# A change to a kernel

A Trainium2 kernel in raw Bass. Each change is traced through the code before it is run; then its result is given, and at the end why.

## The inputs

The reference program's inputs, by name, type and shape:

~~~text
x: float32 [16, 128, 256]
ctx_2048: float32 [16, 128, 256]
itok_BxS_0_1023: int32 [16, 128]
L0_attn_W_qkv: float32 [768, 256]
L0_attn_W_o: float32 [256, 256]
L0_xattn_W_kvc: float32 [256, 64]
L0_xattn_W_dq: float32 [256, 96]
L0_xattn_W_uq: float32 [96, 2048]
L0_xattn_W_qr: float32 [96, 1024]
L0_xattn_W_uk: float32 [64, 2048]
L0_xattn_W_kr: float32 [64, 64]
L0_xattn_W_uv: float32 [64, 2048]
L0_xattn_W_o: float32 [2048, 256]
L0_ffn_gate_w: float32 [16, 256]
L0_ffn_w_gate: float32 [16, 256, 176]
L0_ffn_w_up: float32 [16, 256, 176]
L0_ffn_w_down: float32 [16, 176, 256]
L0_ffn_sw_gate: float32 [256, 352]
L0_ffn_sw_up: float32 [256, 352]
L0_ffn_sw_down: float32 [352, 256]
~~~

## The kernel

This version passes the check below. Parts that the changes do not touch are left out, as marked.

~~~python
from contextlib import ExitStack
import numpy as np
import concourse.bass as bass
from concourse import mybir
ALU = mybir.AluOpType
ACT = mybir.ActivationFunctionType
AX = mybir.AxisListType
F32 = mybir.dt.float32
BF16 = mybir.dt.bfloat16
I32 = mybir.dt.int32
U32 = mybir.dt.uint32
P = 128
TILES, CM = 16, 256
CC = CM // P
H, HD = 16, 16
VW = 32
KVC, QC, R = 64, 96, 64
XHD = 128
LOOKBACK = 8
NEG = -1e30
E, TOPK, EI, CAP = 16, 4, 176, 128
SI = 352
SH = SI // 2
ROWW = CM + E + 1
NTOK = TILES * P
SCALE_A = HD ** -0.5
SCALE_B = float(np.float32(1.0) / np.sqrt(XHD + R).astype(np.float32))
RMS_EPS = 1.1920929e-07
LN_EPS = 1e-5
NOSLOT = 4096
D_RING = 4
def layer(nc, io, y_out):
    ctx = ExitStack()
    with ctx:
        def sb(name, shape, dt=F32):
            return ctx.enter_context(nc.sbuf_tensor(name, shape, dt))
        def sem(name):
            return ctx.enter_context(nc.semaphore(name))
        slots_dram = nc.dram_tensor("slots_dram", (E * CAP, ROWW), F32, kind="Internal").ap()
        y_dram = [nc.dram_tensor(f"y{n}_dram", (NTOK + P, CM), F32, kind="Internal").ap() for n in range(2)]
# ... lines 41 to 48 left out
        minus_half = sb("minus_half", [P, 2 * H])
# ... lines 50 to 147 left out
        e_act = sb("e_act", [P, 2, EI])
        e_mid = sb("e_mid", [P, 2, EI])
        e_midT = sb("e_midT", [EI // 2, 2, 2, P])
        e_out = sb("e_out", [P, 2, CM])
        uqT = score_b[:, 0:12, :].rearrange("p a b -> p (a b)").rearrange("p (h q) -> p h q", q=QC)
        ukT = prob_b[:, 0:8, :].rearrange("p a b -> p (a b)").rearrange("p (h q) -> p h q", q=KVC)
        uvT = prob_b[:, 8:16, :].rearrange("p a b -> p (a b)").rearrange("p (h q) -> p h q", q=KVC)
        wox_lo = prob_bT[:, :, :].rearrange("p a b -> p (a b)").rearrange("p (h o) -> p h o", o=CM)
        wox_hi = [q[:, :, :].rearrange("p a b -> p (a b)").rearrange("p (h o) -> p h o", o=CM) for q in (qq_e, qq_o)]
        empty_row = ex[:, 0, :]
        halves = [t[:, 8 * g:8 * g + 8, :].rearrange("p a b -> p (a b)")
                  for t in (score_b, prob_b, prob_bT, prob_a) for g in range(2)]
        fin_in = (halves[0:4], halves[4:8])
        fin_out = [t[:, :, :].rearrange("p a b -> p (a b)") for t in (qq_e, qq_o)] + [
            qr_cos[:, :, :].rearrange("p a b -> p (a b)"), qr_sin[:, :, :].rearrange("p a b -> p (a b)")]
        fin_mv = sb("fin_mv", [P, 4, 2])
        fin_stats = sb("fin_stats", [P, 4, 6])
        fin_var = sb("fin_var", [P, 4])
        fin_rstd = sb("fin_rstd", [P, 4])
        bank = [ctx.enter_context(nc.psum_tensor(f"bank{i}", [P, 512], F32)) for i in range(8)]
        SA, SB, SC = bank[0:4], bank[4:7], bank[7]
        const_in = sem("const_in")
        waited = sem("waited")
        wqkv_in, wlate_in = sem("wqkv_in"), sem("wlate_in")
        wqk_in, wvo_in = sem("wqk_in"), sem("wvo_in")
        zeros_out = sem("zeros_out")
        dve_setup = sem("dve_setup")
        pool_zeros = sem("pool_zeros")
        empty_in = sem("empty_in")
        wqk_psum = sem("wqk_psum")
        wqk_sb = sem("wqk_sb")
        wvo_psum = sem("wvo_psum")
        wvo_sb = sem("wvo_sb")
        xT_in, x_in_s, ctxT_in, seg_in = sem("xT_in"), sem("x_in_s"), sem("ctxT_in"), sem("seg_in")
        (chain_a_rope, chain_a_att, chain_a_norm, chain_b_latent, chain_b_mask, chain_b_max, chain_b_att,
         chain_b_norm, chain_c_top, chain_c_choose, chain_c_slot, chain_c_mid, chain_d_mid, chain_e_norm) = (
            sem(f"chain_{n}") for n in ("a_rope", "a_att", "a_norm", "b_latent", "b_mask", "b_max", "b_att",
                                        "b_norm", "c_top", "c_choose", "c_slot", "c_mid", "d_mid", "e_norm"))
        chain_a_rs, chain_a_rstd, chain_b_rstd, chain_e_rstd, chain_seen = (
            sem(f"chain_{n}") for n in ("a_rs", "a_rstd", "b_rstd", "e_rstd", "seen"))
        a_qk_psum = sem("a_qk_psum")
        a_qkv = sem("a_qkv")
# ... lines 190 to 238 left out
        c_logit = sem("c_logit")
# ... lines 240 to 243 left out
        c_slot = sem("c_slot")
# ... lines 245 to 247 left out
        c_mid = sem("c_mid")
# ... lines 249 to 263 left out
        e_var, e_rstd, e_done, final_out = sem("e_var"), sem("e_rstd"), sem("e_done"), sem("final_out")
        def at(eng, s, value):
            if not isinstance(value, int) or value > 0:
                eng.wait_ge(s, value)
        def link(eng, s, base):
            n = [0]
            def f(ins):
                n[0] += 1
                ins.then_inc(s, 1)
                eng.wait_ge(s, base + n[0])
            return f
        def two_ago(e, i, back):
            if isinstance(i, int):
                return e - 1
            return e - 1 if back <= 2 else e
        def alone(eng):
            eng.sem_inc(waited, 1)
        def earlier_pairs(i, k):
            return 2 * i + (k - 3) // 2
        def run_steps(step, eng):
            step(0, None, None)
            step(1, 0, None)
            step(2, 1, 0)
            with eng.Fori(3, TILES) as i:
                step(i, i - 1, i - 2)
            step(None, TILES - 1, TILES - 2)
            step(None, None, TILES - 1)
        def run_experts(step, eng):
            for k in range(D_RING):
                step(0, k)
            with eng.Fori(1, E // D_RING) as i:
                for k in range(D_RING):
                    step(i, k)
            for k in range(3):
                step(E // D_RING, k)
        def have(i, k, n):
            if isinstance(i, int):
                return 0 <= D_RING * i + k - n < E
            return True
        block = ctx.enter_context(nc.Block())
        @block.sync
        def _(eng):
            chunked = "(c p) n -> p c n"
            def load_xT(t):
                eng.dma_start(xT[:, :, :], io["xT"][bass.ds(t, 1), :, :].rearrange(
                    "b (c p) s -> p (b c) s", p=P)).then_inc(xT_in, 16)
            def load(dst, name, s):
                eng.dma_start(dst[:, :, :], io[name].rearrange(chunked, p=P)).then_inc(s, 16)
# ... lines 312 to 336 left out
            def load_expert(i, k):
                e = D_RING * i + k
                at(eng, d_gu_psum, e - D_RING + 1 if not isinstance(i, int) or i else 0)
                eng.dma_start(ew[:, k, :, :], io["ew"][bass.ds(e, 1), :, :].rearrange(
                    "e (c p) n -> p (e c) n", p=P)).then_inc(ew_in[k], 16)
            def load_slots(i, k):
                e = D_RING * i + k
                at(eng, d_copied, e - D_RING + 1 if not isinstance(i, int) or i else 0)
                at(eng, d_xT_psum, e - D_RING + 1 if not isinstance(i, int) or i else 0)
                eng.dma_start(ex[:, k, :], slots_dram[bass.ds(e * CAP, CAP), :]).then_inc(ex_in[k], 16)
            for k in range(D_RING):
                load_expert(0, k)
            def store_shared(t):
                eng.wait_ge(c_y, t + 1)
                eng.dma_start(y_dram[0][bass.ds(t * P, P), :], row[:, 0:CM]).then_inc(y_out_s, 16)
                eng.dma_start(y_dram[1][bass.ds(t * P, P), :], y_sb[:, :]).then_inc(y_out_s, 16)
# ... lines 353 to 382 left out
            for g in range(4):
                for n in range(2):
                    yv = y_dram[n][0:NTOK, :].rearrange(tokens, p=P, j=4)
                    eng.dma_start(fin_in[n][g], yv[g]).then_inc(yl_in[g], 16)
            for g in range(4):
                eng.wait_ge(e_done, g + 1)
                eng.dma_start(ov[g], fin_out[g]).then_inc(final_out, 16)
            eng.wait_ge(final_out, 16 * 4)
        @block.tensor
        def _(eng):
            def turn(out, in_):
                return eng.transpose(out, in_, ident[0:in_.shape[0], 0:in_.shape[0]])
# ... lines 395 to 400 left out
            def a_project_v(t):
                for c in range(CC):
                    mm = eng.matmul(SA[1][:, 0:CM], xT[:, c, :], wqkv[:, c, 2 * CM:3 * CM],
                                    start=c == 0, stop=c == CC - 1)
                mm.then_inc(a_qkv, 1)
            def a_turn(t):
                if isinstance(t, int) and t == 0:
                    eng.wait_ge(const_in, 16 * 10)
                eng.wait_ge(a_qk, t + 1)
                at(eng, a_attT, t)
                for s in range(2):
                    for g in range(4):
                        heads = qk_pad[:, H * s + 4 * g:H * s + 4 * g + 4, :].rearrange("p h d -> p (h d)")
                        mm = turn(SA[2 + s][:, P * g:P * g + P], heads)
                    mm.then_inc(a_tr, 1)
            def a_scores(t, g):
                if g == 0:
                    eng.wait_ge(a_qT, t + 1)
                    eng.wait_ge(a_kT, t + 1)
                    eng.wait_ge(a_v, t + 1)
                for j in range(4):
                    rows = slice(32 * j, 32 * j + HD)
                    mm = eng.matmul(SA[j][:, P * g:P * g + P], kT[rows, g, :], qT[rows, g, :],
                                    start=True, stop=True)
                mm.then_inc(a_score, 1)
# ... lines 426 to 432 left out
            def a_turn_raw(t):
                eng.wait_ge(a_raw, t + 1)
                for g in range(4):
                    mm = turn(SA[2][:, P * g:P * g + P], att_raw[:, g, :])
                mm.then_inc(a_raw_turned, 1)
            def a_turn_out(t):
                eng.wait_ge(a_att, t + 1)
                for c in range(CC):
                    mm = turn(SA[3][:, P * c:P * c + P], att_a[:, P * c:P * c + P])
                mm.then_inc(a_attT_psum, 1)
# ... lines 443 to 472 left out
            def b_queries(t, half):
                eng.wait_ge(b_qc, t + 1)
                for use, bk in enumerate((SB[1], SB[2], SB[0])):
# ... lines 476 to 481 left out
                    for j in range(4):
                        pair = slice(P * (4 * half + j), P * (4 * half + j) + P)
                        w = wqk[:, pair] if use == 2 else wqr[:, use, pair]
                        mm = eng.matmul(bk[:, P * j:P * j + P], w, qcT[:, :], start=True, stop=True)
                    mm.then_inc(b_q_psum, 1)
            def b_scores(t, g):
                if g % 2 == 0:
                    eng.wait_ge(b_rope, 4 * t + 2 + g)
                    eng.wait_ge(b_nope, 2 * t + 1 + g // 2)
                if g < 2:
                    eng.wait_ge(b_rot, 4 * t + 3 + g)
                elif g == 3:
                    eng.wait_ge(b_score, 4 * t + 1)
                for j in range(4):
                    h = 4 * g + j
                    qq, kk = (qq_e, kk_e) if h % 2 == 0 else (qq_o, kk_o)
                    mm = eng.matmul(SB[(1 + g) % 3][:, P * j:P * j + P], qq[:, h // 2, :], kk[:, :],
                                    start=True, stop=True)
                mm.then_inc(b_score_psum, 1)
# ... lines 501 to 508 left out
            def b_values(t, half):
                eng.wait_ge(b_pT, 4 * t + 2 + 2 * half)
                for odd in range(2):
                    heads = prob_bT[:, 8 * half + odd:8 * half + 8:2, :]
                    mm = eng.matmul(SB[half][KVC * odd:KVC * odd + KVC, :].rearrange("p (j q) -> p j q", q=P),
                                    v_b[:, :], heads, start=True, stop=True)
                mm.then_inc(b_av, 1)
            def b_out(t, half):
                eng.wait_ge(b_attT, 2 * t + half + 1)
                for j in range(4 * half, 4 * half + 4):
                    mm = eng.matmul(SB[0][:, 0:CM], att_bT[:, j, :], wvo[:, j, :],
                                    start=j == 0, stop=j == H // 2 - 1)
                if half == 1:
                    mm.then_inc(b_wo, 1)
            def c_turn(t):
                eng.wait_ge(b_x2, t + 1)
                at(eng, c_y, t)
                for c in range(CC):
                    mm = turn(SC[:, P * c:P * c + P], x2[:, P * c:P * c + P])
                mm.then_inc(c_xT_psum, 1)
            def c_router(t):
                eng.wait_ge(c_xT, t + 1)
                for c in range(CC):
                    mm = eng.matmul(SC[:, 0:E], x2T[:, c, :], wgate[:, c, :], start=c == 0, stop=c == CC - 1)
                mm.then_inc(c_logit_psum, 1)
            def c_up(t, half):
                if half == 0:
                    eng.wait_ge(c_logit, t + 1)
                else:
                    eng.wait_ge(c_mid, 2 * t + 1)
                for c in range(CC):
                    mm = eng.matmul(SC[:, 0:2 * SH], x2T[:, c, :], wsh[:, c, 2 * SH * half:2 * SH * (half + 1)],
                                    start=c == 0, stop=c == CC - 1)
                mm.then_inc(c_gu_psum, 1)
            def c_ranks(t):
                eng.wait_ge(c_chosen, t + 1)
                eng.wait_ge(c_mid, 2 * t + 2)
                eng.matmul(SC[:, 0:E], earlier[:, :], chosen_bf[:, :], start=True, stop=False)
                eng.matmul(SC[:, 0:E], ones_bf[:, :], seen_bf[:, :], start=False, stop=True).then_inc(c_rank, 1)
            def c_turn_mid(t):
                eng.wait_ge(c_slot, t + 1)
                for c in range(3):
                    n = min(P, SI - P * c)
                    mm = turn(SC[0:n, P * c:P * c + P], sh_mid[:, P * c:P * c + n])
                mm.then_inc(c_midT_psum, 1)
            def c_out(t):
                eng.wait_ge(c_midT, t + 1)
                for c in range(3):
                    n = min(P, SI - P * c)
                    mm = eng.matmul(SC[:, 0:CM], sh_midT[0:n, c, :], wshd[0:n, c, :], start=c == 0, stop=c == 2)
                mm.then_inc(c_down, 1)
            def multiply_wqk():
                eng.wait_ge(wqk_in, 16 * 2)
                for h in range(H):
                    mm = eng.matmul(bank[4 + h // 8][0:QC, KVC * (h % 8):KVC * (h % 8) + KVC], uqT[:, h, :],
                                    ukT[:, h, :], start=True, stop=True)
                    if h % 8 == 7:
                        mm.then_inc(wqk_psum, 1)
# ... lines 567 to 577 left out
            def step(a, b, c):
# ... lines 579 to 584 left out
                if b is None and c is None:
                    multiply_wqk()
                if b is not None:
                    b_latent(b)
                if c is not None:
                    c_turn(c)
                if b is not None:
                    b_queries(b, 0)
                if c is not None:
                    c_router(c)
                if b is not None:
                    b_queries(b, 1)
                    b_scores(b, 0)
                    b_scores(b, 1)
                if c is not None:
                    c_up(c, 0)
                if a is not None:
                    a_turn(a)
                if b is not None:
                    b_scores(b, 2)
                    b_scores(b, 3)
                if a is not None:
                    a_scores(a, 0)
                    a_scores(a, 1)
                if b is not None:
                    b_turn(b, 0)
                if a is not None:
                    a_scores(a, 2)
                    a_scores(a, 3)
                if b is None and c is None:
                    multiply_wvo()
                if b is not None:
                    b_turn(b, 1)
                if c is not None:
                    c_up(c, 1)
                if b is not None:
                    b_turn(b, 2)
                    b_turn(b, 3)
                if a is not None:
                    a_values(a)
                if b is not None:
                    b_values(b, 0)
                if a is not None:
                    a_turn_raw(a)
                if b is not None:
                    b_values(b, 1)
                if c is not None:
                    c_ranks(c)
                if a is not None:
                    a_turn_out(a)
                if b is not None:
                    b_out(b, 0)
                if a is not None:
                    a_out(a)
                if b is not None:
                    b_out(b, 1)
                if c is not None:
                    c_turn_mid(c)
                    c_out(c)
            eng.wait_ge(wqkv_in, 16)
            run_steps(step, eng)
            def expert(i, k):
                if have(i, k, 0):
                    e = D_RING * i + k
                    eng.wait_ge(ex_in[k], 16 * (i + 1))
                    at(eng, d_xT, two_ago(e, i, 0))
                    for c in range(CC):
                        mm = turn(bank[k % 2][:, P * c:P * c + P], ex[:, k, P * c:P * c + P])
                    mm.then_inc(d_xT_psum, 1)
                if have(i, k, 1):
                    e, s = D_RING * i + k - 1, (k - 1) % D_RING
                    eng.wait_ge(ew_in[s], 16 * (i + 1 if k >= 1 else i))
                    eng.wait_ge(d_xT, e + 1)
# ... lines 658 to 682 left out
        def _(eng):
            def a_value_copy(t):
                eng.wait_ge(a_qkv, t + 1)
                at(eng, a_av, t)
                eng.activation(v_a[:, :, 0:HD], SA[1][:, 0:CM].rearrange("p (h d) -> p h d", d=HD),
                               ACT.Copy).then_inc(a_v, 1)
            def a_q_copy(t):
                eng.wait_ge(a_tr, 2 * t + 1)
                at(eng, a_score, 4 * t)
                eng.activation(qT[:, :, :], SA[2][:, :].rearrange("p (g q) -> p g q", q=P),
                               ACT.Copy).then_inc(a_qT, 1)
            def a_k_copy(t):
                eng.wait_ge(a_tr, 2 * t + 2)
                at(eng, a_score, 4 * t)
                eng.activation(kT[:, :, :], SA[3][:, :].rearrange("p (g q) -> p g q", q=P),
                               ACT.Copy).then_inc(a_kT, 1)
            def a_raw_copy(t):
                eng.wait_ge(a_av, t + 1)
                at(eng, a_raw_turned, t)
                eng.activation(att_raw[:, :, :], SA[0][:, :].rearrange("p (g q) -> p g q", q=P),
                               ACT.Copy).then_inc(a_raw, 1)
            def a_exps(t):
                eng.wait_ge(a_score, 4 * t + 4)
                at(eng, a_av, t)
                for j in range(4):
                    eng.activation(prob_a[:, 4 * j:4 * j + 4, :], SA[j][:, :].rearrange("p (g q) -> p g q", q=P),
                                   ACT.Exp, scale=SCALE_A).then_inc(a_exp, 1)
            def a_att_copy(t):
                eng.wait_ge(a_attT_psum, t + 1)
                at(eng, a_wo, t)
                eng.activation(att_aT[:, :, :], SA[3][:, 0:CM].rearrange("p (c q) -> p c q", q=P),
                               ACT.Copy).then_inc(a_attT, 1)
# ... lines 715 to 727 left out
            def b_nope_copy(t, half):
                eng.wait_ge(b_q_psum, 6 * t + 3 * half + 3)
                at(eng, b_score_psum, 4 * t)
                src = SB[0][:, :].rearrange("p (j q) -> p j q", q=P)
                eng.activation(qq_e[0:KVC, 4 * half:4 * half + 4, :], src[0:KVC], ACT.Copy)
                eng.activation(qq_o[KVC:2 * KVC, 4 * half:4 * half + 4, :], src[KVC:2 * KVC],
                               ACT.Copy).then_inc(b_nope, 1)
            def b_exps(t, g):
                eng.wait_ge(b_score, 4 * t + g + 1)
                at(eng, b_pT_psum, 4 * t)
                for j in range(4):
                    h = 4 * g + j
                    ins = eng.activation(prob_b[:, h, :], score_b[:, h, :], ACT.Exp, bias=negmax_b[:, h:h + 1],
                                         accum_out=den_b[:, h:h + 1])
                ins.then_inc(b_prob, 1)
            def b_prob_copy(t, g):
                eng.wait_ge(b_pT_psum, 4 * t + g + 1)
                at(eng, b_av, 2 * t)
                eng.activation(prob_bT[:, 4 * g:4 * g + 4, :], SB[(2 + g) % 3][:, :].rearrange(
                    "p (j q) -> p j q", q=P), ACT.Copy).then_inc(b_pT, 1)
# ... lines 748 to 761 left out
            def c_router_exp(t):
                eng.wait_ge(c_logit, t + 1)
                eng.wait_ge(c_top, t + 1)
                eng.activation(gexp[:, :], logit[:, :], ACT.Exp, bias=neg_top[:, :],
                               accum_out=gsum[:, :]).then_inc(c_gexp, 1)
            def c_gate_exp(t, half):
                eng.wait_ge(c_gu_psum, 2 * t + half + 1)
                at(eng, c_mid, 2 * t)
                eng.activation(sh_exp[:, half, :], SC[:, 0:SH], ACT.Tanh, scale=0.5).then_inc(c_gexp2, 1)
            def c_mid_copy(t):
                eng.wait_ge(c_midT_psum, t + 1)
# ... lines 773 to 776 left out
            def copy_wqk():
                for b in range(2):
                    eng.wait_ge(wqk_psum, b + 1)
                    eng.activation(wqk[:, 512 * b:512 * b + 512], bank[4 + b][0:QC, :], ACT.Copy).then_inc(wqk_sb, 1)
# ... lines 781 to 791 left out
            def step(a, b, c):
                if b is not None:
                    b_input_copy(b)
                if a is not None:
                    a_value_copy(a)
                if b is None and c is None:
                    copy_wqk()
                if b is not None:
                    b_latent_copy(b)
                if c is not None:
                    c_input_copy(c)
                if b is not None:
                    b_nope_copy(b, 0)
                if c is not None:
                    c_router_exp(c)
                if b is not None:
                    b_nope_copy(b, 1)
                    b_exps(b, 0)
                if c is not None:
                    c_gate_exp(c, 0)
                if a is not None:
                    a_q_copy(a)
                    a_k_copy(a)
                if b is not None:
                    b_exps(b, 1)
                    b_exps(b, 2)
                    b_prob_copy(b, 0)
                    b_exps(b, 3)
                    b_prob_copy(b, 1)
                if a is not None:
                    a_exps(a)
                if b is not None:
                    b_prob_copy(b, 2)
                if c is not None:
                    c_gate_exp(c, 1)
                if b is not None:
                    b_prob_copy(b, 3)
                if b is None and c is None:
                    copy_wvo()
                if a is not None:
                    a_raw_copy(a)
                if b is not None:
                    b_att_copy(b, 0)
                    b_att_copy(b, 1)
                if a is not None:
# ... lines 837 to 846 left out
            def expert(i, k):
# ... lines 848 to 852 left out
                    eng.activation(exT[:, k % 2, :, :], bank[k % 2][:, 0:CM].rearrange("p (c q) -> p c q", q=P),
                                   ACT.Copy).then_inc(d_xT, 1)
                if have(i, k, 1):
                    e, s = D_RING * i + k - 1, (k - 1) % D_RING
                    eng.wait_ge(d_gu_psum, e + 1)
                    at(eng, d_mid, two_ago(e, i, 1 - k))
                    eng.activation(e_exp[:, s % 2, :], bank[2 + s % 2][:, 0:EI], ACT.Tanh, scale=0.5)\
                       .then_inc(d_exp, 1)
                if have(i, k, 2):
                    e, s = D_RING * i + k - 2, (k - 2) % D_RING
                    eng.wait_ge(d_midT_psum, e + 1)
                    at(eng, d_down, two_ago(e, i, 2 - k))
                    eng.activation(e_midT[:, s % 2, :, :], bank[4 + s % 2][0:EI // 2, 0:2 * P].rearrange(
                        "p (c q) -> p c q", q=P), ACT.Copy).then_inc(d_midT, 1)
            run_experts(expert, eng)
        @block.vector
        def _(eng):
            def a_rope(t):
                eng.wait_ge(a_qk_psum, t + 1)
                then = link(eng, chain_a_rope, 3 * t)
                pairs = "p (i two) -> p i two"
                eng.tensor_tensor(qk_cos[:, :], SA[0][:, :], cos_a[:, :], ALU.mult)
                src = SA[0][:, :].rearrange(pairs, two=2)
                dst = qk_sin[:, :].rearrange(pairs, two=2)
                tab = sin_a[:, :].rearrange(pairs, two=2)
                eng.tensor_tensor(dst[:, :, 0:1], src[:, :, 1:2], tab[:, :, 0:1], ALU.mult)
                then(eng.tensor_tensor(dst[:, :, 1:2], src[:, :, 0:1], tab[:, :, 1:2], ALU.mult))
                then(eng.tensor_tensor(qk_rot[:, :], qk_cos[:, :], qk_sin[:, :], ALU.add))
                then(eng.tensor_tensor(qk_sq[:, :], qk_rot[:, :], qk_rot[:, :], ALU.mult))
                at(eng, a_rs, t)
                eng.tensor_reduce(qk_ss[:, :], qk_sq[:, :].rearrange("p (i d) -> p i d", d=HD), AX.X, ALU.add)\
                   .then_inc(a_ss, 1)
            def a_scale(t):
                eng.wait_ge(a_rs, t + 1)
                at(eng, a_tr, 2 * t)
                eng.tensor_tensor(qk_pad[:, :, 0:HD], qk_rot[:, :].rearrange("p (i d) -> p i d", d=HD),
                                  qk_rs[:, :, None].to_broadcast([P, 2 * H, HD]), ALU.mult).then_inc(a_qk, 1)
            def a_normalise(t):
                eng.wait_ge(a_raw_turned, t + 1)
                then = link(eng, chain_a_att, t)
                heads = SA[2][:, :].rearrange("p (h d) -> p h d", d=VW)
                then(eng.reciprocal(rec_a[:, :, None], heads[:, :, HD:HD + 1]))
                at(eng, a_attT_psum, t)
                eng.tensor_tensor(att_a[:, :].rearrange("p (h d) -> p h d", d=HD), heads[:, :, 0:HD],
                                  rec_a[:, :, None].to_broadcast([P, H, HD]), ALU.mult).then_inc(a_att, 1)
            def norm(which, res, out, then, var_s, rstd_s, t, done_s):
                then(eng.bn_stats(stats[which][:, :], res[:, :]))
                alone(eng)
                eng.bn_aggr(mv[which][:, :], stats[which][:, :]).then_inc(var_s, 1)
                eng.wait_ge(rstd_s, t + 1)
                eng.tensor_scalar(out[:, :], res[:, :], mv[which][:, 0:1], rstd[which][:, :],
                                  ALU.subtract, ALU.mult).then_inc(done_s, 1)
            def a_residual(t):
                eng.wait_ge(a_wo, t + 1)
                eng.wait_ge(x_in_s, 16 * (t + 1))
                eng.tensor_tensor(res_a[:, :], SA[1][:, 0:CM], x_in[:, :], ALU.add).then_inc(a_res, 1)
                eng.wait_ge(a_res, t + 1)
                at(eng, b_keep, t)
                at(eng, b_in_psum, t)
                norm("a", res_a, x1, link(eng, chain_a_norm, t), a_var, a_rstd, t, a_x1)
            def b_rotate_keys(t):
                eng.wait_ge(b_qc, t + 1)
                at(eng, b_score_psum, 4 * t)
                then = link(eng, chain_b_latent, t)
                eng.tensor_tensor(kr_cos[:, :], SB[0][:, P:2 * P], cos_b[:, :], ALU.mult)
                then(eng.tensor_tensor(kr_sin[:, :], SB[0][:, 2 * P:3 * P], sin_b[:, :], ALU.mult))
                eng.tensor_tensor(kk_e[R:2 * R, :], kr_cos[R:2 * R, :], kr_sin[R:2 * R, :], ALU.add)
                eng.tensor_tensor(kk_o[0:R, :], kr_cos[0:R, :], kr_sin[0:R, :], ALU.add).then_inc(b_keys, 1)
            def b_rotate(t, half):
                at(eng, b_rope, 4 * t)
                for use, dst, tab, bk in ((0, qr_cos, cos_b, SB[1]), (1, qr_sin, sin_b, SB[2])):
                    eng.wait_ge(b_q_psum, 6 * t + 3 * half + use + 1)
                    eng.tensor_tensor(dst[:, half, :].rearrange("p (j q) -> p j q", q=P),
                                      bk[:, :].rearrange("p (j q) -> p j q", q=P),
                                      tab[:, None, :].to_broadcast([P, 4, P]), ALU.mult).then_inc(b_rot, 1)
            def b_rotate_add(t, half):
                eng.wait_ge(b_rot, 4 * t + 2 * half + 2)
                at(eng, b_score_psum, 4 * t)
                for dst, rows in ((qq_e, slice(R, 2 * R)), (qq_o, slice(0, R))):
                    eng.tensor_tensor(dst[rows, 4 * half:4 * half + 4, :].rearrange("p j q -> p (j q)"),
                                      qr_cos[rows, half, :], qr_sin[rows, half, :], ALU.add).then_inc(b_rope, 1)
            def b_window(t):
                eng.wait_ge(seg_in, 16 * (t + 1))
                at(eng, b_score, 4 * t)
                then = link(eng, chain_b_mask, 3 * t)
                then(eng.tensor_copy(seg_f[:, :], seg[:, :]))
                then(eng.tensor_scalar(mask_d[:, :], key_pos[:, :], seg_f[:, :], None, ALU.subtract))
                then(eng.tensor_scalar(mask_b[:, :], mask_d[:, :], 0.0, NEG, ALU.is_gt, ALU.mult))
                eng.tensor_scalar(mask_d[:, :], mask_d[:, :], -float(LOOKBACK), NEG, ALU.is_lt, ALU.mult)\
                   .then_inc(b_mask, 1)
                eng.wait_ge(b_mask, 2 * t + 1)
                eng.tensor_tensor(mask_b[:, :], mask_b[:, :], mask_d[:, :], ALU.add).then_inc(b_mask, 1)
                eng.wait_ge(b_mask, 2 * t + 2)
            def b_maxima(t, g):
                eng.wait_ge(b_score_psum, 4 * t + g + 1)
                at(eng, b_prob, 4 * t)
                then = link(eng, chain_b_max, 4 * t + g)
                alone(eng)
                for j in range(4):
                    h = 4 * g + j
                    ins = eng.tensor_tensor_reduce(score_b[:, h, :], SB[(1 + g) % 3][:, P * j:P * j + P],
                                                   mask_b[:, :], SCALE_B, -3.0e38, ALU.add, ALU.max,
                                                   max_b[:, h:h + 1])
                then(ins)
                eng.tensor_scalar(negmax_b[:, 4 * g:4 * g + 4], max_b[:, 4 * g:4 * g + 4], -1.0, None,
                                  ALU.mult).then_inc(b_score, 1)
            def b_weigh(t, g):
                eng.wait_ge(b_prob, 4 * t + g + 1)
                heads = slice(4 * g, 4 * g + 4)
                link(eng, chain_b_att, 4 * t + g)(eng.reciprocal(rec_b[:, heads], den_b[:, heads]))
                eng.tensor_tensor(prob_b[:, heads, :], prob_b[:, heads, :],
                                  rec_b[:, heads, None].to_broadcast([P, 4, P]), ALU.mult).then_inc(b_weights, 1)
            def b_residual(t):
                eng.wait_ge(b_wo, t + 1)
                eng.wait_ge(b_keep, t + 1)
                eng.tensor_tensor(res_b[:, :], SB[0][:, 0:CM], x1_keep[:, :], ALU.add).then_inc(b_res, 1)
                eng.wait_ge(b_res, t + 1)
                at(eng, c_row, t)
                at(eng, c_xT_psum, t)
                norm("b", res_b, x2, link(eng, chain_b_norm, t), b_var, b_rstd, t, b_x2)
            def c_logits(t):
                eng.wait_ge(c_logit_psum, t + 1)
                at(eng, c_gexp, t)
                eng.tensor_copy(logit[:, :], SC[:, 0:E]).then_inc(c_logit, 1)
                eng.wait_ge(c_logit, t + 1)
                eng.tensor_reduce(neg_top[:, :], logit[:, :], AX.X, ALU.max, negate=True).then_inc(c_top, 1)
            def c_choose(t):
                eng.wait_ge(c_gexp, t + 1)
                then = link(eng, chain_c_choose, 14 * t)
                then(eng.reciprocal(grec[:, :], gsum[:, :]))
                then(eng.tensor_scalar(gprob[:, :], gexp[:, :], grec[:, :], None, ALU.mult))
                alone(eng)
                then(eng.max(top8[:, :], gprob[:, :]))
                alone(eng)
                then(eng.max_index(top_no[:, :], top8[:, :], gprob[:, :]))
                then(eng.tensor_copy(top_nof[:, :], top_no[:, :]))
                then(eng.tensor_scalar(chosen[:, 0, :], expert_no[:, :], top_nof[:, 0:1], None, ALU.is_equal))
                for k in range(1, TOPK):
                    then(eng.scalar_tensor_tensor(chosen[:, k % 2, :], expert_no[:, :], top_nof[:, k:k + 1],
                                                  chosen[:, (k - 1) % 2, :], ALU.is_equal, ALU.add))
                mask = chosen[:, (TOPK - 1) % 2, :]
                at(eng, c_rank, t)
                eng.tensor_copy(chosen_bf[:, :], mask).then_inc(c_chosen, 1)
                then(eng.tensor_tensor(wsel[:, :], gprob[:, :], mask, ALU.mult))
                then(eng.tensor_reduce(wsum[:, 0:1], wsel[:, :], AX.X, ALU.add))
                then(eng.tensor_scalar(wsum[:, 1:2], wsum[:, 0:1], 1e-20, None, ALU.add))
                then(eng.reciprocal(wrec[:, :], wsum[:, 1:2]))
                at(eng, c_sent, 16 * TOPK * t)
                then(eng.tensor_scalar(row[:, CM:CM + E], wsel[:, :], wrec[:, :], None, ALU.mult))
                eng.tensor_scalar(row[:, ROWW - 1:ROWW].bitcast(I32), row[:, ROWW - 1:ROWW].bitcast(I32),
                                  float(P), None, ALU.add).then_inc(c_row, 1)
            def c_slots(t):
                eng.wait_ge(c_rank, t + 1)
                then = link(eng, chain_c_slot, 3 * t)
                eng.tensor_tensor(slot_u[:, :], slot_base[:, :], SC[:, 0:E], ALU.subtract)
                then(eng.scalar_tensor_tensor(slot_v[:, :], SC[:, 0:E], float(CAP), chosen[:, (TOPK - 1) % 2, :],
                                              ALU.is_lt, ALU.mult))
                eng.tensor_tensor(seen_bf[:, :], seen_bf[:, :], chosen_bf[:, :], ALU.add)
                then(eng.tensor_tensor(slot_s[:, :], slot_u[:, :], slot_v[:, :], ALU.mult))
                alone(eng)
                then(eng.max(slot8[:, :], slot_s[:, :]))
                at(eng, c_sent, 16 * TOPK * t)
                eng.tensor_scalar(slot_no[:, :], slot8[:, :], -1.0, float(NOSLOT), ALU.mult, ALU.add)\
                   .then_inc(c_slot, 1)
            def c_middle(t, half):
                eng.wait_ge(c_gexp2, 2 * t + half + 1)
                then = link(eng, chain_c_mid, 2 * t + half)
                then(eng.scalar_tensor_tensor(sh_act[:, half, :], sh_exp[:, half, :], 1.0, SC[:, 0:SH],
                                              ALU.add, ALU.mult))
                at(eng, c_midT_psum, t)
                eng.scalar_tensor_tensor(sh_mid[:, SH * half:SH * half + SH], sh_act[:, half, :], 0.5,
                                         SC[:, SH:2 * SH], ALU.mult, ALU.mult).then_inc(c_mid, 1)
            def c_result(t):
                eng.wait_ge(c_down, t + 1)
                at(eng, y_out_s, 32 * t)
                eng.tensor_copy(y_sb[:, :], SC[:, 0:CM]).then_inc(c_y, 1)
# ... lines 1029 to 1032 left out
            eng.memset(ones_bf[:, :], 1.0).then_inc(dve_setup, 1)
            eng.wait_ge(dve_setup, 4)
            eng.wait_ge(const_in, 16 * 10)
            def step(a, b, c):
                if a is not None:
                    a_rope(a)
                if b is not None:
                    b_rotate_keys(b)
                    b_window(b)
                    b_rotate(b, 0)
                if c is not None:
                    c_logits(c)
                if b is not None:
                    b_rotate_add(b, 0)
                    b_rotate(b, 1)
                    b_maxima(b, 0)
                if a is not None:
                    a_scale(a)
                if b is not None:
                    b_rotate_add(b, 1)
                    b_maxima(b, 1)
                if c is not None:
                    c_middle(c, 0)
                if b is not None:
                    b_weigh(b, 0)
                    b_maxima(b, 2)
                    b_weigh(b, 1)
                    b_maxima(b, 3)
                    b_weigh(b, 2)
                    b_weigh(b, 3)
                if c is not None:
                    c_choose(c)
                    c_middle(c, 1)
                if a is not None:
                    a_normalise(a)
                if c is not None:
                    c_slots(c)
                if a is not None:
                    a_residual(a)
                if b is not None:
                    b_residual(b)
                if c is not None:
                    c_result(c)
            run_steps(step, eng)
            def expert(i, k):
                if have(i, k, 1):
                    e, s = D_RING * i + k - 1, (k - 1) % D_RING
                    b = bank[2 + s % 2]
                    eng.wait_ge(d_exp, e + 1)
                    then = link(eng, chain_d_mid, e)
                    then(eng.scalar_tensor_tensor(e_act[:, s % 2, :], e_exp[:, s % 2, :], 1.0, b[:, 0:EI],
                                                  ALU.add, ALU.mult))
                    at(eng, d_midT_psum, two_ago(e, i, 1 - k))
                    eng.scalar_tensor_tensor(e_mid[:, s % 2, :], e_act[:, s % 2, :], 0.5, b[:, EI:2 * EI],
                                             ALU.mult, ALU.mult).then_inc(d_mid, 1)
                if have(i, k, 1):
                    e, s = D_RING * i + k - 1, (k - 1) % D_RING
# ... lines 1090 to 1092 left out
                    eng.tensor_copy(e_weight[:, s:s + 1], ex[:, s, bass.ds(e + CM, 1)]).then_inc(d_copied, 1)
                if have(i, k, 3):
                    e, s = D_RING * i + k - 3, (k - 3) % D_RING
                    eng.wait_ge(d_copied, e + 1)
                    eng.wait_ge(d_down, e + 1)
                    at(eng, d_added[s % 2], 16 * earlier_pairs(i, k))
                    eng.tensor_scalar(e_out[:, s % 2, :], bank[6 + s % 2][:, 0:CM], e_weight[:, s:s + 1],
                                      None, ALU.mult).then_inc(d_out, 1)
            run_experts(expert, eng)
            for g in range(4):
                eng.wait_ge(yl_in[g], 32)
                then = link(eng, chain_e_norm, 2 * g)
                fin = fin_in[0][g]
                then(eng.tensor_tensor(fin, fin, fin_in[1][g], ALU.add))
                for j in range(4):
                    ins = eng.bn_stats(fin_stats[:, j, :], fin[:, CM * j:CM * j + CM])
                then(ins)
                at(eng, e_done, g)
                for j in range(4):
                    ins = eng.bn_aggr(fin_mv[:, j, :], fin_stats[:, j, :])
                ins.then_inc(e_var, 1)
                eng.wait_ge(e_rstd, g + 1)
                for j in range(4):
                    ins = eng.tensor_scalar(fin_out[g][:, CM * j:CM * j + CM], fin[:, CM * j:CM * j + CM],
                                            fin_mv[:, j, 0:1], fin_rstd[:, j:j + 1], ALU.subtract, ALU.mult)
                ins.then_inc(e_done, 1)
        @block.gpsimd
        def _(eng):
            def root(var_ap, eps_tile, out, chain, base, done_s, eps, scale=None):
                alone(eng)
                if scale is None:
                    ins = eng.tensor_scalar(eps_tile, var_ap, eps, None, ALU.add)
                else:
                    ins = eng.tensor_scalar(eps_tile, var_ap, scale, eps, ALU.mult, ALU.add)
                link(eng, chain, base)(ins)
                n = eps_tile.shape[1]
                eng.tensor_tensor(out, eps_tile, minus_half[:, 0:n], ALU.pow).then_inc(done_s, 1)
            def b_copy(t):
                eng.wait_ge(a_x1, t + 1)
                at(eng, b_res, t)
                alone(eng)
                eng.tensor_copy(x1_keep[:, :], x1[:, :]).then_inc(b_keep, 1)
            def a_root(t):
                eng.wait_ge(a_ss, t + 1)
                at(eng, a_qk, t)
                root(qk_ss[:, :], qk_ms[:, :], qk_rs[:, :], chain_a_rs, t, a_rs, RMS_EPS, 1.0 / HD)
            def a_causal(t):
                for j in range(4):
                    eng.wait_ge(a_exp, 4 * t + j + 1)
                    alone(eng)
                    pj = prob_a[:, 4 * j:4 * j + 4, :]
                    eng.affine_select(out=pj, in_=pj, compare_op=ALU.is_ge, fill=zero, base=0,
                                      pattern=[[0, 4], [1, P]], channel_multiplier=-1).then_inc(a_masked, 1)
            def a_norm_root(t):
                eng.wait_ge(a_var, t + 1)
                at(eng, a_x1, t)
                root(mv["a"][:, 1:2], var_eps["a"][:, :], rstd["a"][:, :], chain_a_rstd, t, a_rstd, LN_EPS)
            def b_norm_root(t):
                eng.wait_ge(b_var, t + 1)
                at(eng, b_x2, t)
                root(mv["b"][:, 1:2], var_eps["b"][:, :], rstd["b"][:, :], chain_b_rstd, t, b_rstd, LN_EPS)
            def c_send(t):
                eng.wait_ge(c_slot, t + 1)
                eng.wait_ge(c_row, 2 * t + 2)
                if isinstance(t, int) and t == 0:
                    eng.wait_ge(zeros_out, 16 * (E + 2))
                alone(eng)
                for k in range(TOPK):
                    eng.indirect_dma_start(
                        out=slots_dram[:, :], out_offset=bass.IndirectOffsetOnAxis(ap=slot_no[:, k:k + 1], axis=0),
                        in_=row[:, :], in_offset=None, bounds_check=last_slot, oob_is_err=False)\
                       .then_inc(c_sent, 16)
            zero = eng.to_reg(0.0)
            last_slot, last_row = eng.to_reg(E * CAP - 1), eng.to_reg(NTOK + P - 1)
            eng.memset(ex[:, :, :], 0.0).then_inc(pool_zeros, 1)
            eng.memset(minus_half[:, :], -0.5).then_inc(pool_zeros, 1)
            eng.wait_ge(pool_zeros, 2)
            def step(a, b, c):
                if b is not None:
                    b_copy(b)
                if a is not None:
                    a_root(a)
                    a_causal(a)
                if c is not None:
                    c_send(c)
                if a is not None:
                    a_norm_root(a)
                if b is not None:
                    b_norm_root(b)
            run_steps(step, eng)
            def expert(i, k):
                if have(i, k, 3):
                    e, s = D_RING * i + k - 3, (k - 3) % D_RING
                    eng.wait_ge(d_out, e + 1)
                    at(eng, d_added[s % 2], 16 * earlier_pairs(i, k))
                    alone(eng)
                    eng.indirect_dma_start(
                        out=y_dram[s % 2][:, :],
                        out_offset=bass.IndirectOffsetOnAxis(ap=etok[:, s:s + 1], axis=0),
                        in_=e_out[:, s % 2, :], in_offset=None, bounds_check=last_row, oob_is_err=True,
                        compute_op=ALU.add).then_inc(d_added[s % 2], 16)
            eng.wait_ge(y_out_s, 32 * TILES)
            run_experts(expert, eng)
            for g in range(4):
                eng.wait_ge(e_var, g + 1)
                root(fin_mv[:, :, 1], fin_var[:, :], fin_rstd[:, :], chain_e_rstd, g, e_rstd, LN_EPS)
def _tables():
    pos = np.arange(P, dtype=np.float32)
    inv_a = (1.0 / np.float32(10000.0) ** (np.arange(0, HD, 2, dtype=np.float32) / np.float32(HD))).astype(np.float32)
    ang_a = np.repeat(pos[:, None] * inv_a[None, :], 2, axis=1)
    sign_a = np.tile(np.array([-1, 1], np.float32), HD // 2)
    half = R // 2
    inv_b = (1.0 / np.float32(10000.0) ** (np.arange(half, dtype=np.float32) / np.float32(half))).astype(np.float32)
    ang_b = np.tile((pos[:, None] * inv_b[None, :]).T, (4, 1))
    sign_b = np.tile(np.repeat(np.array([-1, 1], np.float32), half), 2)[:, None]
    p = np.arange(P)
    return {
        "ident": np.eye(P, dtype=np.float32),
        "cos_a": np.tile(np.cos(ang_a), (1, 2 * H)).astype(np.float32),
        "sin_a": np.tile(np.sin(ang_a) * sign_a, (1, 2 * H)).astype(np.float32),
        "cos_b": np.cos(ang_b).astype(np.float32),
        "sin_b": (np.sin(ang_b) * sign_b).astype(np.float32),
        "key_pos": np.tile(p.astype(np.float32), (P, 1)),
        "slot_base": np.tile((NOSLOT - CAP * np.arange(E)).astype(np.float32), (P, 1)),
        "expert_no": np.tile(np.arange(E, dtype=np.float32), (P, 1)),
        "earlier": (p[:, None] < p[None, :]).astype(mybir.dt.np(BF16)),
        "token_no": (p - P).astype(np.int32)[:, None],
        "empty_no": (NTOK + p).astype(np.int32)[:, None],
    }
def _layouts(i):
    T = np.ascontiguousarray
# ... lines 1224 to 1249 left out
def kernel(**inputs):
# ... lines 1251 to 1254 left out
    for name, a in {**_layouts({k: np.asarray(v) for k, v in inputs.items()}), **_tables()}.items():
        arrays[f"in_{name}"] = a
        io[name] = nc.dram_tensor(f"in_{name}", a.shape, mybir.dt.from_np(a.dtype), kind="ExternalInput").ap()
    y = nc.dram_tensor("out_y", (TILES, P, CM), F32, kind="ExternalOutput").ap()
# ... lines 1259 to 1262 left out
~~~

## The check

Each version is built for the chip and then run in the instruction-level simulator with its race detector on. The run must end, and the outputs must be finite and agree with the reference within bounds. A version can fail by a data race, a semaphore race, a deadlock, NaN or inf, wrong values, a read of memory that it has not written, or a refusal by the build. The simulator fills memory that was never written with NaN and refuses most reads of bytes that still belong to an earlier tile. The race detector takes semaphore waits and drains, with what follows from them, as order. Queue order serves between TensorE's matmuls and transposes, except in the row-tile case below; on another engine it does not order a compute instruction's write after an earlier compute instruction's read, whatever the distance. It also counts as data races, when nothing orders them, two engines on one PSUM bank and 32-partition quadrant, reads included; two matmuls from different row tiles of one tiling mode into one bank and quadrant; and two Pool instructions in which different Q7 cores both read or both write the same 16 partitions, the cores being counted from each operand's start partition. A wait on an engine's compute instruction covers its earlier compute instructions. Most reads of SBUF or PSUM bytes last written under another tensor's name are refused, padding included.

## Change 1, to the kernel above

~~~diff
--- before.py
+++ after.py
@@ -160,10 +160,12 @@
         fin_in = (halves[0:4], halves[4:8])
         fin_out = [t[:, :, :].rearrange("p a b -> p (a b)") for t in (qq_e, qq_o)] + [
             qr_cos[:, :, :].rearrange("p a b -> p (a b)"), qr_sin[:, :, :].rearrange("p a b -> p (a b)")]
-        fin_mv = sb("fin_mv", [P, 4, 2])
-        fin_stats = sb("fin_stats", [P, 4, 6])
-        fin_var = sb("fin_var", [P, 4])
-        fin_rstd = sb("fin_rstd", [P, 4])
+        fin_mv = sb("fin_mv", [P, 4, 4, 2])
+        fin_stats = sb("fin_stats", [P, 4, 4, 6])
+        fin_neg = sb("fin_neg", [P, 4, 4])
+        fin_var = sb("fin_var", [P, 4, 4])
+        fin_rstd = sb("fin_rstd", [P, 4, 4])
+        fin_bias = sb("fin_bias", [P, 4, 4])
         bank = [ctx.enter_context(nc.psum_tensor(f"bank{i}", [P, 512], F32)) for i in range(8)]
         SA, SB, SC = bank[0:4], bank[4:7], bank[7]
         const_in = sem("const_in")
@@ -533,7 +535,7 @@
                 mm.then_inc(c_logit_psum, 1)
             def c_up(t, half):
                 if half == 0:
-                    eng.wait_ge(c_logit, t + 1)
+                    eng.wait_ge(c_slot, t + 1)
                 else:
                     eng.wait_ge(c_mid, 2 * t + 1)
                 for c in range(CC):
@@ -542,11 +544,11 @@
                 mm.then_inc(c_gu_psum, 1)
             def c_ranks(t):
                 eng.wait_ge(c_chosen, t + 1)
-                eng.wait_ge(c_mid, 2 * t + 2)
+                eng.wait_ge(c_logit, t + 1)
                 eng.matmul(SC[:, 0:E], earlier[:, :], chosen_bf[:, :], start=True, stop=False)
                 eng.matmul(SC[:, 0:E], ones_bf[:, :], seen_bf[:, :], start=False, stop=True).then_inc(c_rank, 1)
             def c_turn_mid(t):
-                eng.wait_ge(c_slot, t + 1)
+                eng.wait_ge(c_mid, 2 * t + 2)
                 for c in range(3):
                     n = min(P, SI - P * c)
                     mm = turn(SC[0:n, P * c:P * c + P], sh_mid[:, P * c:P * c + n])
@@ -597,12 +599,14 @@
                     b_scores(b, 0)
                     b_scores(b, 1)
                 if c is not None:
-                    c_up(c, 0)
+                    c_ranks(c)
                 if a is not None:
                     a_turn(a)
                 if b is not None:
                     b_scores(b, 2)
                     b_scores(b, 3)
+                if c is not None:
+                    c_up(c, 0)
                 if a is not None:
                     a_scores(a, 0)
                     a_scores(a, 1)
@@ -629,7 +633,7 @@
                 if b is not None:
                     b_values(b, 1)
                 if c is not None:
-                    c_ranks(c)
+                    c_turn_mid(c)
                 if a is not None:
                     a_turn_out(a)
                 if b is not None:
@@ -639,7 +643,6 @@
                 if b is not None:
                     b_out(b, 1)
                 if c is not None:
-                    c_turn_mid(c)
                     c_out(c)
             eng.wait_ge(wqkv_in, 16)
             run_steps(step, eng)
@@ -807,14 +810,15 @@
                 if b is not None:
                     b_nope_copy(b, 1)
                     b_exps(b, 0)
-                if c is not None:
-                    c_gate_exp(c, 0)
                 if a is not None:
                     a_q_copy(a)
                     a_k_copy(a)
                 if b is not None:
                     b_exps(b, 1)
                     b_exps(b, 2)
+                if c is not None:
+                    c_gate_exp(c, 0)
+                if b is not None:
                     b_prob_copy(b, 0)
                     b_exps(b, 3)
                     b_prob_copy(b, 1)
@@ -865,6 +869,13 @@
                     eng.activation(e_midT[:, s % 2, :, :], bank[4 + s % 2][0:EI // 2, 0:2 * P].rearrange(
                         "p (c q) -> p c q", q=P), ACT.Copy).then_inc(d_midT, 1)
             run_experts(expert, eng)
+            for g in range(4):
+                eng.wait_ge(e_rstd, g + 1)
+                for j in range(4):
+                    cols = slice(CM * j, CM * j + CM)
+                    ins = eng.activation(fin_out[g][:, cols], fin_in[0][g][:, cols], ACT.Identity,
+                                         bias=fin_bias[:, g, j:j + 1], scale=fin_rstd[:, g, j:j + 1])
+                ins.then_inc(e_done, 1)
         @block.vector
         def _(eng):
             def a_rope(t):
@@ -1045,6 +1056,9 @@
                 if b is not None:
                     b_rotate_add(b, 0)
                     b_rotate(b, 1)
+                if c is not None:
+                    c_choose(c)
+                if b is not None:
                     b_maxima(b, 0)
                 if a is not None:
                     a_scale(a)
@@ -1052,22 +1066,21 @@
                     b_rotate_add(b, 1)
                     b_maxima(b, 1)
                 if c is not None:
-                    c_middle(c, 0)
+                    c_slots(c)
                 if b is not None:
                     b_weigh(b, 0)
                     b_maxima(b, 2)
                     b_weigh(b, 1)
+                if c is not None:
+                    c_middle(c, 0)
+                if b is not None:
                     b_maxima(b, 3)
                     b_weigh(b, 2)
                     b_weigh(b, 3)
                 if c is not None:
-                    c_choose(c)
                     c_middle(c, 1)
                 if a is not None:
                     a_normalise(a)
-                if c is not None:
-                    c_slots(c)
-                if a is not None:
                     a_residual(a)
                 if b is not None:
                     b_residual(b)
@@ -1105,17 +1118,11 @@
                 fin = fin_in[0][g]
                 then(eng.tensor_tensor(fin, fin, fin_in[1][g], ALU.add))
                 for j in range(4):
-                    ins = eng.bn_stats(fin_stats[:, j, :], fin[:, CM * j:CM * j + CM])
+                    ins = eng.bn_stats(fin_stats[:, g, j, :], fin[:, CM * j:CM * j + CM])
                 then(ins)
-                at(eng, e_done, g)
                 for j in range(4):
-                    ins = eng.bn_aggr(fin_mv[:, j, :], fin_stats[:, j, :])
+                    ins = eng.bn_aggr(fin_mv[:, g, j, :], fin_stats[:, g, j, :])
                 ins.then_inc(e_var, 1)
-                eng.wait_ge(e_rstd, g + 1)
-                for j in range(4):
-                    ins = eng.tensor_scalar(fin_out[g][:, CM * j:CM * j + CM], fin[:, CM * j:CM * j + CM],
-                                            fin_mv[:, j, 0:1], fin_rstd[:, j:j + 1], ALU.subtract, ALU.mult)
-                ins.then_inc(e_done, 1)
         @block.gpsimd
         def _(eng):
             def root(var_ap, eps_tile, out, chain, base, done_s, eps, scale=None):
@@ -1172,10 +1179,10 @@
                     b_copy(b)
                 if a is not None:
                     a_root(a)
+                if c is not None:
+                    c_send(c)
+                if a is not None:
                     a_causal(a)
-                if c is not None:
-                    c_send(c)
-                if a is not None:
                     a_norm_root(a)
                 if b is not None:
                     b_norm_root(b)
@@ -1195,7 +1202,11 @@
             run_experts(expert, eng)
             for g in range(4):
                 eng.wait_ge(e_var, g + 1)
-                root(fin_mv[:, :, 1], fin_var[:, :], fin_rstd[:, :], chain_e_rstd, g, e_rstd, LN_EPS)
+                then = link(eng, chain_e_rstd, 2 * g)
+                eng.tensor_scalar(fin_neg[:, g, :], fin_mv[:, g, :, 0], -1.0, None, ALU.mult)
+                then(eng.tensor_scalar(fin_var[:, g, :], fin_mv[:, g, :, 1], LN_EPS, None, ALU.add))
+                then(eng.tensor_tensor(fin_rstd[:, g, :], fin_var[:, g, :], minus_half[:, 0:4], ALU.pow))
+                eng.tensor_tensor(fin_bias[:, g, :], fin_neg[:, g, :], fin_rstd[:, g, :], ALU.mult).then_inc(e_rstd, 1)
 def _tables():
     pos = np.arange(P, dtype=np.float32)
     inv_a = (1.0 / np.float32(10000.0) ** (np.arange(0, HD, 2, dtype=np.float32) / np.float32(HD))).astype(np.float32)
~~~

### Trace

1. Hunks in order.
- `fin_mv`, `fin_stats`, `fin_var`, `fin_rstd` gain a group axis; `fin_neg`, `fin_bias` are new SBUF.
- `c_up(t, 0)` waits `c_slot` instead of `c_logit`; `c_ranks` waits `c_logit` instead of `c_mid`; `c_turn_mid` waits `c_mid` 2t+2 instead of `c_slot`. All write SC (bank 7).
- TensorE order: `c_ranks` after `b_scores(b, 1)`, `c_up(c, 0)` after `b_scores(b, 3)`, `c_turn_mid` where `c_ranks` stood.
- ScalarE: `c_gate_exp(c, 0)` moves behind `b_exps(b, 2)`; a final loop with `ACT.Identity` increments `e_done`.
- VectorE: `c_choose` before `b_maxima(b, 0)`, `c_slots` after `b_maxima(b, 1)`, `c_middle(c, 0)` after `b_weigh(b, 1)`; final loop loses its output and two waits.
- Pool: `c_send` before `a_causal`; final loop writes `fin_neg`, `fin_var`, `fin_rstd`, `fin_bias`, with chain base 2g.

2. Does every user of SC still follow the previous one? For tile t: `c_turn` waits `c_y` t. ScalarE's copy leads to `c_xT`, on which `c_router` waits. VectorE's `tensor_copy(logit, SC[:, 0:E]).then_inc(c_logit, 1)` is the reader, and `c_ranks` waits `c_logit` t+1 besides `c_chosen`. `c_slots` waits `c_rank` t+1 and reads SC twice; its last instruction increments `c_slot`, covering both reads, and `c_up(t, 0)` waits it. Then `c_gu_psum` 2t+1, tanh, `c_gexp2`, `c_middle`, `c_mid` 2t+1, `c_up(t, 1)`; next `c_mid` 2t+2 and `c_turn_mid`; `c_midT`, `c_out`, `c_down`, `c_y`. Each handover of the bank has a wait. The old wait of `c_up` on `c_logit` is implied, since `c_slot` lies behind it.

3. Are rank operands current? `c_ranks(t)` reads `chosen_bf`, incremented by `c_chosen`, and `seen_bf`, last added by `c_slots(t-1)` earlier on VectorE, which a wait on `c_chosen` covers. The add in `c_slots(t)` follows `c_rank` t+1, so TensorE has finished reading. `chosen_bf` is rewritten only after `at(eng, c_rank, t)`. The link counts still match: `c_choose` has 9 + 5 = 14 links, `c_slots` has 3. The start=True matmul resets the bank's bits, and nothing else accumulates there at the time. Ranks are the same values as before.

4. Can the new orders lock up? Middle trip, a=5, b=4, c=3. VectorE reaches `c_choose(3)` after `b_rotate(4, 1)`, needing `c_gexp` from `c_router_exp`, whose producer `c_logits` comes earlier, as does `b_nope_copy(4, 0)` on ScalarE. TensorE reaches `c_ranks(3)` after `b_scores(4, 1)`, which need only `b_rotate_add(4, 0)`, `b_rotate(4, 1)` and `b_nope`. `b_maxima(4, 0)` and `(4, 1)` need those two score groups, already issued. Between them `a_scale` needs `a_root(5)`, which stands before `c_send` on Pool. So `c_slots(3)` runs and `c_up(3, 0)` is released.

5. Continued: `b_scores(4, 2)` needs `b_rope` 20, from `b_rotate_add(4, 1)`, ahead of `c_slots`; `b_scores(4, 3)` needs `b_score` 17. `b_weigh(4, 1)` needs `b_exps(4, 1)`, behind `a_q_copy`; that waits `a_turn(5)`, which precedes `b_scores(4, 2)`. `c_middle(3, 0)` needs `c_gate_exp(3, 0)`, behind `b_exps(4, 2)`, which needs `b_maxima(4, 2)`, earlier on VectorE. `b_maxima(4, 3)` then feeds `b_exps(4, 3)`, after that tanh. `c_up(3, 1)` gets `c_mid` 7. Progress holds; `b_turn`'s waits are left out.

6. Does the moved `c_turn_mid` block? It needs `c_mid` 8 from `c_middle(3, 1)`, which follows `b_weigh(4, 3)`; that needs `b_exps(4, 3)` only. Its tanh stands behind `b_prob_copy(4, 2)`, fed by a transpose issued after `c_up(3, 1)`. `a_turn_out` then waits `a_att` from `a_normalise`, after `c_middle(3, 1)` and fed by `a_turn_raw`, already issued. First trips with c None skip these calls. The last, `step(None, None, 15)`, leaves the plain chain of step 2.

7. Pool: `c_send(3)` waits `c_slot` 4 and `c_row` 8. One `c_row` increment is in `c_choose`; the other is on an omitted line and is not guessed at. `a_causal(5)` now waits behind `c_send`, but `c_slots` needs no masked probability, so the wait ends. `slot_no` and `row` are still guarded by `c_sent`, 64 per tile.

8. Final loop, producers. VectorE adds the two halves, links, runs four `bn_stats`, links, four `bn_aggr`, then `e_var`. The dropped `at(eng, e_done, g)` protected reused `fin_mv`; now `[:, g, j, :]` gives each group its own bytes, so VectorE may run ahead to `e_var` 4.

9. Pool, g=0: `fin_neg` and `fin_var` are written, the latter linked at chain 1, a wait that covers `fin_neg` too. `pow` writes `fin_rstd`, linked at 2. The product reads `fin_neg` and `fin_rstd`. For g=3 the base is 6, counts 7 and 8. Is one Q7 core reading another's output a danger, as the Trainium skill's GPSIMD page warns for consecutive Pool instructions? All operands start at partition 0 and the links wait anyway. Shapes are all [128, 4]; `minus_half[:, 0:4]` was filled and waited on through `pool_zeros`.

10. The missing `alone` before the Pool `tensor_scalar`: a `tensor_tensor` after a link's wait carries none either, and the old VectorE `bn_aggr` stood directly behind a wait. `alone` only increments `waited`; no data order depends on it.

11. ScalarE: the Trainium skill's ScalarE page gives func(scale * in + bias) with [128,1] pointer operands, so Identity yields x·rstd − mean·rstd, the old result. `e_rstd` g+1 comes from Pool's last instruction, behind `e_var`, so `fin`, `fin_bias` and `fin_rstd` are complete. `fin_out` reuses `qq_e`, `qq_o`, `qr_cos`, `qr_sin`: their earlier TensorE and VectorE readers lie behind `d_midT_psum` and `e_var`. The sync queue waits `e_done` g+1, which now has ScalarE as its only incrementer, after all four columns.

12. Space grows by 608 bytes per partition, too little to matter.

13. Weighing: no fault is found on the printed lines. The riskiest new access is `c_up(t, 0)` overwriting ranks in SC, closed by `eng.wait_ge(c_slot, t + 1)`. Omitted bodies, chiefly the other `c_row` increment, leave some doubt. The forecast is that the version passes.

Verdict before the run: it passes the check (chance of passing: 88 in 100).

### Result

The version passed the check.

## Why change 1 passed

A near version deadlocked:

~~~text
DeadlockException: Deadlock detected!
simulate(): machine quiescent with 15 timeline(s) still parked — deadlock:
  Core 0: ACT waits for DVE, DVE waits for ACT.
  The program has branches, so an instruction said to be still to come may never run.
  Core 0: ACT is stuck at I-1468 (EventSemaphore, just before kernel.py:743): b_score (Sem172) is 7 and must be >= 8. DVE I-2204 (TensorScalarPtr, kernel.py:967) would add 1, but comes 11 instructions after I-2193, where DVE is stuck; 8 more instructions would add to it.
[cut]
~~~

From that version to this one:

~~~diff
--- before.py
+++ after.py
@@ -817,9 +817,10 @@
                     b_exps(b, 1)
                     b_exps(b, 2)
+                if c is not None:
+                    c_gate_exp(c, 0)
+                if b is not None:
                     b_prob_copy(b, 0)
                     b_exps(b, 3)
                     b_prob_copy(b, 1)
-                if c is not None:
-                    c_gate_exp(c, 0)
                 if a is not None:
                     a_exps(a)
~~~

The easiest place to break was the two-way handover between ScalarE and VectorE. VectorE now runs `c_middle(c, 0)` before `b_maxima(b, 3)`, and `c_middle` waits `c_gexp2` 2t + 1, which `c_gate_exp(c, 0)` raises. ScalarE's `b_exps(b, 3)` waits `b_score` 4t + 4, which `b_maxima(b, 3)` raises. The tanh must therefore stand ahead of `b_exps(b, 3)`, and it does: `c_gate_exp(c, 0)` follows `b_exps(b, 2)` directly, and of VectorE that needs only `b_maxima(b, 2)`, which stands earlier there than `c_middle(c, 0)`.

The near version put the tanh after `b_exps(b, 3)` and `b_prob_copy(b, 1)`. Its message has ACT parked with `b_score` 7 needing 8: 4·1 + 3 + 1, so `b_exps(1, 3)` in `step(2, 1, 0)`, where c is 0 for the first time. DVE stands 11 instructions ahead of the one that would raise it, likely at the `c_gexp2` wait of `c_middle(0, 0)`; that part of the message is cut. Each queue held the instruction the other needed.

SC stays ordered because the new waits follow the new order: `c_logit` before `c_ranks`, `c_slot` before `c_up(t, 0)`, `c_mid` 2t + 2 before `c_turn_mid`. The deciding rule, in-order queues with blocking waits, comes from the code and the message.

On a chip. No chip run of this version is shown, and a pass in the simulator leaves that open.

The trace in hindsight. The forecast was right. Step 5 decided it: `c_middle(3, 0)` needs the tanh "behind `b_exps(4, 2)`", and `b_exps(4, 3)` comes "after that tanh", the very order whose reversal parked the near version. The 14 links of `c_choose` and the 608 bytes recount correctly. Step 7 left the second `c_row` increment open and step 5 the waits of `b_turn`, both on omitted lines; the passing run shows that neither stops the program. The trace named the `c_slot` wait as the riskiest access, while the tanh's place was the tighter one, though it was traced and closed.

To carry over. When work is reordered on two in-order queues that feed each other, list for each moved instruction the wait it serves on the other queue, and check that the producer does not stand behind a wait which that other queue raises only later.
